# A change to a kernel

A Trainium2 kernel in raw Bass. Each change is traced through the code before it is run; then its result is given, and at the end why.

## The inputs

From the reference program:

~~~python
kernel_name = 'mk_cond_resid_d2_seqx_r4_fb6a28'
~~~

The reference program's inputs, by name, type and shape:

~~~text
x: float32 [4, 512, 256]
cond_1024: float32 [4, 256]
L0_cond_w_q: float32 [256, 256]
L0_cond_b_q: float32 [256]
L0_cond_w_k: float32 [256, 256]
L0_cond_b_k: float32 [256]
L0_cond_w_v: float32 [256, 256]
L0_cond_b_v: float32 [256]
L0_cond_w_o: float32 [256, 256]
L0_cond_b_o: float32 [256]
L0_cond_w_f1: float32 [256, 1024]
L0_cond_b_f1: float32 [1024]
L0_cond_w_f2: float32 [1024, 256]
L0_cond_b_f2: float32 [256]
L0_cond_w_ada: float32 [256, 1536]
L0_cond_b_ada: float32 [1536]
L1_cond_Wx: float32 [256, 1024]
L1_cond_Wh: float32 [256, 1024]
L1_cond_b: float32 [1024]
~~~

## The kernel

This version passes the check below. Parts that the changes do not touch are left out, as marked.

~~~python
import math
from contextlib import ExitStack
import numpy as np
import concourse.bass as bass
from concourse import mybir
F32 = mybir.dt.float32
F16 = mybir.dt.float16
I32 = mybir.dt.int32
ALU = mybir.AluOpType
ACT = mybir.ActivationFunctionType
AX = mybir.AxisListType
B, T, D, H, FF, P = 4, 512, 256, 16, 1024, 128
HD = D // H
KD = D // P
KF = FF // P
NB = T // P
NT = B * NB
HP = H // 2
# ... lines 19 to 26 left out
QK_UP = 256.0
H_UP = 2.0 ** 14
SERIES_BELOW = 0.01
class Chain:
    def __init__(self, eng, sem, held, per_round):
        self.eng, self.sem, self.held, self.per_round, self.base, self.n = eng, sem, held, per_round, 0, 0
    def round(self, number):
        self.base, self.n = (number - 1) * self.per_round, 0
    def link(self, ins):
        self.n += 1
        ins.then_inc(self.sem, 1)
        self.eng.wait_ge(self.sem, self.base + self.n)
# ... lines 39 to 48 stand in the diff
    with ctx:
        def sb(name, shape, dt=F32):
            return ctx.enter_context(nc.sbuf_tensor(name, shape, dt))
# ... lines 52 to 55 left out
        wf2 = sb("wf2", [P, KF, D])
# ... lines 57 to 60 left out
        bf2 = sb("bf2", [P, D])
# ... lines 62 to 72 left out
        kT = sb("kT", [P, B, HP, T], F16)
# ... lines 74 to 83 left out
        big = sb("big", [P, 2, NB, 2 * P])
        wh = big[:, :, :, :].rearrange("p a b c -> p (a b c)").rearrange("p (k n) -> p k n", k=KD)
        place = sb("place", [P, 4 * B * D])
        wqkv = place[:, 0:1536].rearrange("p (k a d) -> p k a d", k=KD, a=3)
        bqkv = place[:, 1536:2304].rearrange("p (a d) -> p a d", a=3)
        lin = place[:, 2304:3072].rearrange("p (a d) -> p a d", a=3)
# ... lines 90 to 102 stand in the diff
        c0T = sb("c0T", [P, KD, B])
        h0c = sb("h0c", [P, GC, B])
# ... lines 105 to 123 left out
        bank = [psum[:, i, :] for i in range(8)]
        pF, pO, pA = bank[5], bank[6], bank[7]
        def x_tile(j, b):
            return xs[:, j % 2, b, :] if isinstance(j, int) else xs[:, bass.ds(j % 2, 1), b, :].rearrange("p o d -> p (o d)")
        def half_words(i):
            return bank[i].bitcast(F16)
# ... lines 130 to 138 left out
        def hold(eng, name, value):
            eng.wait_ge(s[name], value)
            eng.sem_inc(s["held"], 1)
        at = {}
        def num(name, w=1):
            if name not in at:
                at[name] = (sum(v[1] for v in at.values()), w)
                assert sum(v[1] for v in at.values()) <= NUMBERS
            o, w = at[name]
            return sc[:, o:o + w]
# ... lines 149 to 190 left out
        def clip(ch, dst, nsq, w, a, b, done=None):
            g = nc.gpsimd
            ch.link(g.tensor_scalar(a, nsq, TINY, None, ALU.max))
            power(ch, b, a, HALF_DOWN, w)
            last = g.tensor_scalar(dst, b, REACH, 1.0, ALU.mult, ALU.min)
            if done is None:
                ch.link(last)
            else:
# ... lines 199 to 211 stand in the diff
            sp.dma_start(c0, cond).then_inc(s["ld_c"], 16)
            sp.dma_start(wada, w_ada.rearrange("(k p) n -> p k n", p=P)).then_inc(s["ld_c"], 16)
# ... lines 214 to 241 left out
        def _(pool):
# ... lines 243 to 265 left out
            with pool.Fori(0, NT) as k:
                ch.round(k + 2)
                hold(pool, "p_f", k + 1)
                g.tensor_tensor(vs[:, bass.ds(k % B, 1), bass.ds(k // B, 1), :, 0:HD].rearrange("p o r h e -> p (o r h) e"),
                                lin[:, 2, :].rearrange("p (h e) -> p h e", e=HD),
                                num("f", 48)[:, 2 * H:3 * H].unsqueeze(2).to_broadcast([P, H, HD]), ALU.mult).then_inc(s["p_v"], 1)
# ... lines 272 to 280 stand in the diff
                ch.link(g.tensor_tensor(N("cb"), N("ca"), N("n2i"), ALU.mult))
                g.tensor_tensor(N("ar"), N("cb"), N("s1"), ALU.mult).then_inc(s[ar], 1)
                hold(pool, th, n)
# ... lines 284 to 290 left out
                ch.link(g.tensor_scalar(N("ca"), N("cb"), EPS, None, ALU.max))
                power(ch, N("den"), N("ca"), DOWN, w)
                ch.link(g.tensor_tensor(N("al"), N("cd"), N("den"), ALU.mult))
# ... lines 294 to 301 stand in the diff
                n = j + 1
                ch.round(n)
# ... lines 304 to 306 left out
                ch.link(g.tensor_scalar(fr, fr, 1.0 / HEAD, None, ALU.mult))
                ch.link(g.tensor_tensor(num("ha", B * H), fr, fr, ALU.mult))
# ... lines 309 to 335 stand in the diff
                ch.full()
            hold(pool, "p_hk", NT)
# ... lines 338 to 342 left out
        def _(pe):
            mm, tr = nc.tensor.matmul, nc.tensor.transpose
# ... lines 345 to 404 left out
            def q_transposed(n):
                pe.wait_ge(s["t_q"], n)
                for hp in range(HP):
                    last = tr(half_words(3)[:, hp * P:(hp + 1) * P],
                              stack[:, 2 * hp:2 * hp + 2, :, :].rearrange("p h a e -> p (h a e)"), ident16[:])
# ... lines 410 to 416 stand in the diff
                for kc in range(NB):
                    last = mm(bank[2][:, h * (HD + 1):(h + 1) * (HD + 1)], big[:, hp % 2, kc, e * P:(e + 1) * P],
                              vs[:, bass.ds(k % B, 1), kc, h, :].rearrange("p o e -> p (o e)"),
# ... lines 420 to 442 stand in the diff
                if 1 <= t <= B:
                    b = t - 1
# ... lines 445 to 449 left out
                    last.then_inc(s["t_oT"], 1)
                if 2 <= t <= B + 1:
# ... lines 452 to 458 stand in the diff
                        last = mm(bank[3 + b % 2][:, 0:D], uT[:, b % 2, kc, :], wo[:, kc, :], start=kc == 0, stop=kc == KD - 1)
                    last.then_inc(s["t_mo"], 1)
            def pe_norm(n):
                pe.wait_ge(s["t_xn"], n)
                for c in range(KD):
                    last = tr(bank[0][:, c * P:(c + 1) * P], xn[:, c * P:(c + 1) * P], ident[:])
                last.then_inc(s["t_xT"], 1)
            def pe_hidden(n, q, more):
                if q == 0:
                    pe.wait_ge(s["t_us"], n)
# ... lines 469 to 499 stand in the diff
                    last = tr(bank[4][:, c * P:(c + 1) * P], x24[:, b, c * P:(c + 1) * P], ident[:])
                last.then_inc(s["t_XT"], 1)
            def pe_gates(j, b, half):
# ... lines 503 to 507 left out
                for gi in range(GC // 2):
                    c = CHUNK[half * (GC // 2) + gi]
                    for kc in range(KD):
# ... lines 511 to 522 stand in the diff
                                last = mm(gate_cols(bk, gi, 1)[:, 0, :, 0:2],
                                          wh16[:, half, kc, (g0 + gi) * P:(g0 + gi + 1) * P], h16[:, kc, :, :],
                                          start=gi == 0 and kc == 0 and half == 0, stop=gi == ng - 1 and kc == KD - 1 and half == 1,
                                          skip_group_check=True)
# ... lines 527 to 535 left out
            pe.wait_ge(s["p_v"], NT + 1)
# ... lines 537 to 585 stand in the diff
            A = nc.scalar.activation
# ... lines 587 to 599 left out
            def norm_x(k, b, first):
                if not first:
                    act.wait_ge(s["p_xT"], k)
                A(xn[:], xin[:, bass.ds(k, 1), :].rearrange("p o d -> p (o d)") if not first else xin[:, 0, :], ACT.Identity,
                  scale=kap[:, bass.ds(k, 1)] if not first else kap[:, 0:1],
                  bias=kmn[:, bass.ds(k, 1)] if not first else kmn[:, 0:1]).then_inc(s["p_xn"], 1)
                act.wait_ge(s["p_xT"], k + 1)
                for c in range(KD):
                    last = A(uT[:, 0, c, :], bank[0][:, c * P:(c + 1) * P], ACT.Identity,
                             scale=adac[:, KD + c, bass.ds(b, 1)] if not first else adac[:, KD + c, 0:1],
# ... lines 610 to 617 left out
            with act.Fori(0, NT) as k:
# ... lines 619 to 622 left out
                A(num("lss", 51), num("ss", 51), ACT.Ln).then_inc(s["p_ln"], 1)
                act.wait_ge(s["p_ln"], k + 1)
                A(num("rss", 51), num("lss", 51), ACT.Exp, scale=-0.5).then_inc(s["p_r"], 1)
# ... lines 626 to 648 stand in the diff
            def act_heads2(j):
                hold(act, "t_ss", j + 1)
                nc.scalar.preload_act_table_set("natural_log_exp_and_others")
                A(num("lh", B * H), num("mh", B * H), ACT.Ln).then_inc(s["t_lh"], 1)
# ... lines 653 to 655 left out
            def act_project(j, t):
                if 1 <= t <= B:
# ... lines 658 to 661 left out
                    A(uT[:, b % 2, :, :].rearrange("p c t -> p (c t)"), bank[b % 2][:, 0:D], ACT.Copy).then_inc(s["t_oc"], 1)
            def act_squares(j, b, ready, ready_g, done):
# ... lines 664 to 677 stand in the diff
                A(num(f"L{B}", B), num(f"z{B}", B), ACT.Ln).then_inc(s["t_L"], 1)
                nc.scalar.preload_act_table_set("exp_and_others")
            def act_norm(n, b):
                A(xn[:], x24[:, b], ACT.Identity, scale=num("kapw", B)[:, b:b + 1], bias=num("kmnw", B)[:, b:b + 1]).then_inc(s["t_xn"], 1)
            def act_norm2(n, b):
                act.wait_ge(s["t_xT"], n)
                for c in range(KD):
                    last = A(uT[:, 0, c, :], bank[0][:, c * P:(c + 1) * P], ACT.Identity,
                             scale=adac[:, 4 * KD + c, b:b + 1], bias=adac[:, 3 * KD + c, b:b + 1])
# ... lines 687 to 708 stand in the diff
                A(uT[:, b % 2, :, :].rearrange("p c t -> p (c t)"), bank[4][:, 0:D], ACT.Copy).then_inc(s["t_Xc"], 1)
            def act_gates(j, b, half):
                n = B * j + b + 1
                act.wait_ge(s["t_xw"], 2 * n - 1 + half)
                for gi in range(GC // 2):
                    gg = half * (GC // 2) + gi
# ... lines 715 to 723 stand in the diff
                else:
# ... lines 725 to 731 stand in the diff
                A(cmul[:, :, 1], gF[:].rearrange("p (c e) -> p e c", e=3)[:, 2], ACT.Tanh).then_inc(s["l_tF"], 1)
                act.wait_ge(s["l_gO"], m)
# ... lines 734 to 823 stand in the diff
            d.memset(qbd[:], 0.0).then_inc(s["l_init"], 1)
            d.memset(vs[:, :, :, :, HD:HD + 1], 1.0).then_inc(s["l_init"], 1)
# ... lines 826 to 845 left out
            def link(ins):
                nonlocal nv
                nv += 1
                ins.then_inc(s["vchain"], 1)
                v.wait_ge(s["vchain"], nv)
# ... lines 851 to 881 left out
            for g0 in range(GC):
                c = CHUNK[g0]
                src, w = wh[:, :, c * P:(c + 1) * P], tmp[:, 0:KD * P].rearrange("p (k n) -> p k n", k=KD)
# ... lines 885 to 895 left out
            with v.Fori(0, NT) as k:
# ... lines 897 to 936 left out
                d.tensor_copy(kl[:, :, HD:2 * HD], kl[:, :, 0:HD]).then_inc(s["p_hk"], 1)
            def q_twice(k):
# ... lines 939 to 951 stand in the diff
                                    num("rd", H).unsqueeze(2).to_broadcast([P, H, HD]), ALU.mult).then_inc(s["t_o"], 1)
            def dve_heads(j):
                v.wait_ge(s["t_sq"], j + 1)
                d.tensor_reduce(num("ssh", B * H), tmp[:].rearrange("p (h e) -> p h e", e=HD), axis=AX.X, op=ALU.add).then_inc(s["t_s1"], 1)
# ... lines 956 to 960 left out
            def dve_project(j, t):
                if t < B:
                    d.tensor_tensor(ga4[:, t].rearrange("p (h e) -> p h e", e=HD), o4[:, t].rearrange("p (h e) -> p h e", e=HD),
                                    num("fr", B * H)[:, t * H:(t + 1) * H].unsqueeze(2).to_broadcast([P, H, HD]), ALU.mult).then_inc(s["t_op"], 1)
                if 2 <= t:
                    b = t - 2
                    if b == 0 and not isinstance(j, int):
                        v.wait_ge(s["o_free"], j)
                    v.wait_ge(s["t_so"], j + 1)
                    v.wait_ge(s["t_mo"], B * j + b + 1)
                    d.scalar_tensor_tensor(a4[:, b], bank[3 + b % 2][:, 0:D], num("sow", B)[:, b:b + 1], bo[:], ALU.mult, ALU.add).then_inc(s["t_a"], 1)
            def dve_dot(j, b, res, ready, done):
# ... lines 973 to 979 stand in the diff
                d.scalar_tensor_tensor(x24[:, b], ga4[:, b], num("bew", B)[:, b:b + 1], x24[:, b], ALU.mult, ALU.add).then_inc(s[done], 1)
                v.wait_ge(s[done], B * j + b + 1)
            def dve_stats(j, b):
                d.bn_stats(mv6[:], x24[:, b]).then_inc(s["t_s6"], 1)
                hold(v, "t_s6", B * j + b + 1)
                d.bn_aggr(mv4[:, b, :], mv6[:]).then_inc(s["t_st"], 1)
            def dve_hidden(n, b, q):
# ... lines 987 to 999 stand in the diff
                v.wait_ge(s["l_A"], m)
                d.tensor_tensor_scan(gA[:], coef[:].rearrange("p c e -> p (c e)"), pA[:, 0:48], 0.0, ALU.mult, ALU.add).then_inc(s["l_gA"], 1)
                v.wait_ge(s["l_F"], m)
                d.tensor_tensor_scan(gF[:], coef[:, 0:8].rearrange("p c e -> p (c e)"), pF[:, 0:24], 0.0, ALU.mult, ALU.add).then_inc(s["l_gF"], 1)
# ... lines 1004 to 1023 left out
            def dve_out(j):
                v.wait_ge(s["o_free"], j + 1)
                v.wait_ge(s["t_XX"], B * (j + 1))
                for b in range(B):
                    v.wait_ge(s["o_T"], j * B + b + 1)
# ... lines 1029 to 1098 stand in the diff
            v.sem_inc(s["t_r4"], 1)
            whole(0, None)
# ... lines 1101 to 1125 left out
~~~

## The check

Each version is built for the chip and then run in the instruction-level simulator with its race detector on. The run must end, and the outputs must be finite and agree with the reference within bounds. A version can fail by a data race, a semaphore race, a deadlock, NaN or inf, wrong values, a read of memory that it has not written, or a refusal by the build. The simulator fills memory that was never written with NaN and refuses most reads of bytes that still belong to an earlier tile.

## Change 1, to the kernel above

~~~diff
--- before.py
+++ after.py
@@ -39,10 +39,15 @@
         self.eng.sem_inc(self.held, 1)
     def full(self):
         assert self.n == self.per_round, (self.n, self.per_round)
-GAP = 2 * HP + 1
-ATT = B * GAP
 NUMBERS = 1100
-HSLOTS = 10
+PAIR_SLOTS = 2 * HP
+ATT = B * PAIR_SLOTS + 2
+HEADS, HEADS_SUM, HEADS_ROOT, WHOLE, PROJECT = 1, 2, 3, 4, 5
+SQUARES = PROJECT + 3
+TANH, SCALE, SUM, LOG, NORM = SQUARES + 5, SQUARES + 7, SQUARES + 8, SQUARES + 13, SQUARES + 16
+HIDDEN, HIDDEN_SLOTS = NORM + 2, 6
+SECOND = tuple(HIDDEN + HIDDEN_SLOTS * 2 * (p + 1) for p in range(2))
+GATES = (HIDDEN + HIDDEN_SLOTS * B, SECOND[1] + 6)
 def bass_hyperbolic_block_then_lstm(nc, x, cond, w_q, b_q, w_k, b_k, w_v, b_v, w_o, b_o, w_f1, b_f1, w_f2, b_f2,
                                     w_ada, b_ada, w_x, w_h, b_l, out):
     ctx = ExitStack()
@@ -90,13 +95,16 @@
         qk = place[:, 3072:3584].rearrange("p (a d) -> p a d", a=2)
         o4, a4, ga4, x24 = (place[:, i * B * D:(i + 1) * B * D].rearrange("p (b d) -> p b d", b=B) for i in range(4))
         waste = place[:, 0:2 * D]
+        waste2 = place[:, 2 * D:4 * D]
         tmp = sb("tmp", [P, FF])
         xn = sb("xn", [P, D])
         uT = sb("uT", [P, 2, KD, P])
         usq = sb("usq", [P, KD, P])
         fT = sb("fT", [P, KF, P])
         c0B = fT[:, :, :].rearrange("p c t -> p (c t)").rearrange("p (k b t) -> p k b t", k=KD, b=B)
-        stack = sb("stack", [P, H, 2, 2 * HD], F16)
+        words = sb("words", [P, H * 2 * HD])
+        stack = words[:].bitcast(F16).rearrange("p (h a e) -> p h a e", h=H, a=2)
+        spare = words[:, 0:D]
         qbd = sb("qbd", [P, HP, 2 * P], F16)
         sc = sb("sc", [P, NUMBERS])
         c0 = xn[0:B, :]
@@ -199,13 +207,42 @@
                 last.then_inc(done, 1)
         CHUNK = (2, 3, 4, 5, 6, 7, 0, 1)
         UNIT = (0.5,) * 4 + (1.0,) * 2 + (0.5,) * 2
-        GATES = ((pA, 4, 4, "l_A"), (pF, 0, 2, "l_F"), (pO, 2, 2, "l_O"))
+        GATE_BANKS = ((pA, 4, 4, "l_A"), (pF, 0, 2, "l_F"), (pO, 2, 2, "l_O"))
         def gate_cols(bk, g0, n):
             return bk[:, g0 * 12:(g0 + n) * 12].rearrange("p (g b e) -> p g b e", b=B, e=3)
         WLOADS = 8
-        BLOCK_LINKS = 84
+        BLOCK_LINKS = 105
         def carried(j, q):
             return (j - 1) * P + q + 1
+        def along_attention(eng, j, step, work):
+            for q in range(2):
+                if step:
+                    step(carried(j, q), q)
+                work(B * j, q, False)
+            with eng.Fori(0, B - 1) as b:
+                base = None if step is None else eng.snap(carried(j, b * PAIR_SLOTS))
+                first = None if step is None else eng.snap(b * PAIR_SLOTS)
+                for q in range(2, PAIR_SLOTS + 2):
+                    if step:
+                        step(base + q, first + q)
+                    work(B * j + b, q, False)
+            for q in range(2, PAIR_SLOTS + 2):
+                i = (B - 1) * PAIR_SLOTS + q
+                if step:
+                    step(carried(j, i), i)
+                work(B * j + B - 1, q, True)
+        class Slots:
+            def __init__(self, j, step):
+                self.j, self.step, self.i = j, step, ATT
+            def until(self, slot):
+                end = min(ATT + slot, P)
+                assert self.i <= end or end == P
+                while self.i < end:
+                    if self.step:
+                        self.step(carried(self.j, self.i), self.i)
+                    self.i += 1
+            def rest(self):
+                self.until(P)
         block = ctx.enter_context(nc.Block())
         @block.sync
         def _(sp):
@@ -272,9 +309,10 @@
                 hold(pool, "p_ns", k + 2)
                 clip(ch, num("su"), num("nu"), 1, num("ca"), num("cb"), s["p_su"])
                 ch.full()
-            def mobius(ch, n, nsq_x, th, ar, ab):
-                w = B
-                N = lambda name: num(name + "w", w)
+            def mobius(ch, n, b0, b1, nsq_x, th, ar, ab):
+                w = b1 - b0
+                N = lambda name: num(name + "w", B)[:, b0:b1]
+                nsq_x = nsq_x[:, b0:b1]
                 clip(ch, N("s1"), N("n1"), w, N("ca"), N("cb"))
                 ch.link(g.tensor_scalar(N("ca"), N("n2"), TINY, None, ALU.max))
                 power(ch, N("n2i"), N("ca"), HALF_DOWN, w)
@@ -294,8 +332,8 @@
                 ch.link(g.tensor_scalar(N("cb"), nsq_x, -1.0, 1.0, ALU.mult, ALU.add))
                 ch.link(g.tensor_tensor(N("cc"), N("cb"), N("fac"), ALU.mult))
                 g.tensor_tensor(N("be"), N("cc"), N("den"), ALU.mult).then_inc(s[ab], 1)
-            def gate_rows(ready, which, j, done):
-                for b in range(B):
+            def gate_rows(ready, which, j, b0, b1, done):
+                for b in range(b0, b1):
                     hold(pool, ready, B * j + b + 1)
                     g.tensor_tensor(ga4[:, b], a4[:, b], gates[:, which, b, :], ALU.mult).then_inc(s[done], 1)
             def pool_block(ch, j):
@@ -309,27 +347,36 @@
                 g.tensor_tensor(num("hc", B * H), num("ha", B * H), num("ssh", B * H), ALU.mult).then_inc(s["t_f"], 1)
                 hold(pool, "t_tot", n)
                 clip(ch, num("sow", B), num("now", B), B, num("caw", B), num("cbw", B), s["t_so"])
-                gate_rows("t_a", 0, j, "t_ga")
+                gate_rows("t_a", 0, j, 0, B, "t_ga")
                 ch.link(g.tensor_copy(num("xqw", B), xsq[:, bass.ds(B * j, B)] if not isinstance(j, int) else xsq[:, 0:B]))
                 hold(pool, "t_n", B * n)
                 hold(pool, "t_xa", B * n)
-                mobius(ch, n, num("xqw", B), "t_th", "t_ar", "t_ab")
+                mobius(ch, n, 0, B, num("xqw", B), "t_th", "t_ar", "t_ab")
                 hold(pool, "t_st", B * n)
                 to_ratio(ch, B, mv4[:, :, 0], mv4[:, :, 1], num("x2q", B), s["t_z"])
                 hold(pool, "t_z", n)
                 hold(pool, "t_L", n)
                 to_norm(ch, B, mv4[:, :, 0], mv4[:, :, 1], num("kapw", B), num("kmnw", B), s["t_km"])
-                for b in range(B):
+                def cut_back(b):
                     hold(pool, "t_ns", B * j + b + 1)
                     c1 = slice(b, b + 1)
                     clip(ch, num("suw", B)[:, c1], num("nuw", B)[:, c1], 1, num("ca"), num("cb"), s["t_fs"])
-                hold(pool, "t_sqf", 2 * B * n)
-                ch.link(g.tensor_tensor(num("nfw", B), num("nf0w", B), num("nf1w", B), ALU.add))
-                clip(ch, num("sfw", B), num("nfw", B), B, num("caw", B), num("cbw", B), s["t_sf"])
-                gate_rows("t_a2", 1, j, "t_ga2")
-                hold(pool, "t_n3", B * n)
-                hold(pool, "t_xa2", B * n)
-                mobius(ch, n, num("x2q", B), "t_th2", "t_ar2", "t_ab2")
+                cut_back(0)
+                cut_back(1)
+                for p in range(2):
+                    b0, b1 = 2 * p, 2 * p + 2
+                    pair = slice(b0, b1)
+                    hold(pool, "t_sqf", 2 * (B * j + b1))
+                    ch.link(g.tensor_tensor(num("nfw", B)[:, pair], num("nf0w", B)[:, pair], num("nf1w", B)[:, pair], ALU.add))
+                    clip(ch, num("sfw", B)[:, pair], num("nfw", B)[:, pair], 2, num("caw", B)[:, pair], num("cbw", B)[:, pair], s["t_sf"])
+                    if p == 0:
+                        cut_back(2)
+                    gate_rows("t_a2", 1, j, b0, b1, "t_ga2")
+                    hold(pool, "t_n3", B * j + b1)
+                    hold(pool, "t_xa2", B * j + b1)
+                    mobius(ch, 2 * j + p + 1, b0, b1, num("x2q", B), "t_th2", "t_ar2", "t_ab2")
+                    if p == 0:
+                        cut_back(3)
                 for b in range(B):
                     hold(pool, "t_X", B * j + b + 1)
                     g.tensor_copy(x_tile(j, b), x24[:, b]).then_inc(s["t_XX"], 1)
@@ -410,7 +457,7 @@
                 last.then_inc(s["t_qT"], 1)
             def weighted(k, hp, e):
                 if e == 0:
-                    pe.wait_ge(s["t_E"], HP * k + hp + 1)
+                    pe.wait_ge(s["t_E"], HP * k + hp + 2)
                     if hp == 0:
                         pe.wait_ge(s["t_o"], k + 1)
                 h = 2 * hp + e
@@ -420,23 +467,23 @@
                               start=kc == 0, stop=kc == NB - 1, skip_group_check=True)
                 if e == 1:
                     last.then_inc(s["t_AV"], 1)
-            def pe_attention(k, q):
+            def scores(k, hp):
+                if hp in (0, HP // 2):
+                    pe.wait_ge(s["t_qc"], 4 * k + (2 if hp == 0 else 4))
+                pe.wait_ge(s["t_E"], HP * k + hp + 1)
+                for kc in range(NB):
+                    last = mm(bank[kc // 2][:, (kc % 2) * 2 * P:(kc % 2 + 1) * 2 * P],
+                              kT[:, bass.ds(k % B, 1), hp, kc * P:(kc + 1) * P].rearrange("p o t -> p (o t)"),
+                              qbd[:, hp, :], start=True, stop=True, skip_group_check=True)
+                last.then_inc(s["t_S"], 1)
+            def pe_attention(k, q, block_ends):
                 hp = q // 2
-                if q == 0:
-                    pe.wait_ge(s["t_qc"], 2 * (k + 1))
                 if q % 2 == 0 and hp < HP:
-                    if hp > 0:
-                        pe.wait_ge(s["t_E"], HP * k + hp)
-                    for kc in range(NB):
-                        last = mm(bank[kc // 2][:, (kc % 2) * 2 * P:(kc % 2 + 1) * 2 * P],
-                                  kT[:, bass.ds(k % B, 1), hp, kc * P:(kc + 1) * P].rearrange("p o t -> p (o t)"),
-                                  qbd[:, hp, :], start=True, stop=True,
-                                  skip_group_check=True)
-                    last.then_inc(s["t_S"], 1)
-                if q % 2 == 1:
-                    weighted(k, hp, 0)
-                elif q > 0:
-                    weighted(k, hp - 1, 1)
+                    scores(k, hp)
+                if q == PAIR_SLOTS and not block_ends:
+                    scores(k + 1, 0)
+                if q >= 2:
+                    weighted(k, hp - 1, q % 2)
                 if q == 3:
                     q_transposed(k + 2)
             def pe_project(j, t):
@@ -452,7 +499,7 @@
                     b = t - 2
                     pe.wait_ge(s["t_oc"], B * j + b + 1)
                     if b == 0:
-                        pe.wait_ge(s["t_qc"], 2 * (B * j + B + 1))
+                        pe.wait_ge(s["t_qc"], 4 * (B * j + B + 1))
                     if b >= 2:
                         pe.wait_ge(s["t_a"], B * j + b - 1)
                     for kc in range(KD):
@@ -469,31 +516,30 @@
                     for c in range(KD):
                         last = mm(bank[2][:, 0:1], usq[:, c, :], ones[:, 0:1], start=c == 0, stop=c == KD - 1)
                     last.then_inc(s["t_nm"], 1)
-                if q < 4:
-                    half, kc = q // 2, q % 2
+                for part in ((0,), (1, 2), (3,), (), (), ())[q]:
+                    half, kc = part // 2, part % 2
                     last = mm(bank[half][:, :], uT[:, 0, kc, :], wf1[:, kc, half * 512:(half + 1) * 512],
                               start=kc == 0, stop=kc == KD - 1)
                     if kc == KD - 1:
                         last.then_inc(s["t_m1"], 1)
-                if q in (3, 4):
-                    half = q - 3
+                if q in (2, 3):
+                    half = q - 2
                     pe.wait_ge(s["t_f1"], 2 * n - 1 + half)
                     for c in range(KF // 2):
                         cc = half * (KF // 2) + c
                         last = tr(bank[2 + half][:, c * P:(c + 1) * P], tmp[:, cc * P:(cc + 1) * P], ident[:])
                     last.then_inc(s["t_fT"], 1)
-                if q >= 4:
-                    if q == 4:
-                        pe.wait_ge(s["t_fc"], 2 * n - 1)
-                        pe.wait_ge(s["t_r4"], n)
-                    for kc in ((0, 1), (2, 3, 4), (5, 6, 7))[q - 4]:
-                        if kc == 4:
-                            pe.wait_ge(s["t_fc"], 2 * n)
-                        last = mm(bank[4][:, 0:D], fT[:, kc, :], wf2[:, kc, :], start=kc == 0, stop=kc == KF - 1)
-                if q == 6:
+                if q == 3:
+                    pe.wait_ge(s["t_fc"], 2 * n - 1)
+                    pe.wait_ge(s["t_r4"], n)
+                for kc in ((), (), (), (0, 1), (2, 3, 4), (5, 6, 7))[q]:
+                    if kc == KF // 2:
+                        pe.wait_ge(s["t_fc"], 2 * n)
+                    last = mm(bank[4][:, 0:D], fT[:, kc, :], wf2[:, kc, :], start=kc == 0, stop=kc == KF - 1)
+                if q == 4 and more:
+                    pe_norm(n + 1)
+                if q == 5:
                     last.then_inc(s["t_m2"], 1)
-                    if more:
-                        pe_norm(n + 1)
             def pe_gates_T(n, b):
                 pe.wait_ge(s["t_X"], n)
                 for c in range(KD):
@@ -511,12 +557,12 @@
                         last = mm(bank[half + 2 * (b % 2)][:, gi * P:(gi + 1) * P], wx[:, kc, c * P:(c + 1) * P], uT[:, b % 2, kc, :],
                                   start=kc == 0, stop=kc == KD - 1, skip_group_check=True)
                 last.then_inc(s["t_xw"], 1)
-                if half == 1 and b < B - 1:
+                if half == 1 and b % 2 == 0:
                     pe_gates_T(n + 1, b + 1)
-            def pe_step(m):
+            def pe_step(m, i):
                 pe.wait_ge(s["l_x"], m)
                 pe.wait_ge(s["l_lo"], m)
-                for bk, g0, ng, made in GATES:
+                for bk, g0, ng, made in GATE_BANKS:
                     for gi in range(ng):
                         for kc in range(KD):
                             for half in range(2):
@@ -537,49 +583,32 @@
             pe.wait_ge(s["l_init"], 2)
             q_transposed(1)
             def whole(j, step):
-                with pe.Fori(0, B) as b:
-                    base = None if step is None else pe.snap(carried(j, b * GAP))
-                    for q in range(GAP):
-                        if step:
-                            step(base + q)
-                        pe_attention(B * j + b, q)
-                at_slot = ATT
-                def slot():
-                    nonlocal at_slot
-                    if step and at_slot < P - 1:
-                        step(carried(j, at_slot))
-                    at_slot += 1
-                for _ in range(3):
-                    slot()
+                along_attention(pe, j, step, pe_attention)
+                at = Slots(j, step)
                 for t in range(B + 2):
-                    slot()
+                    at.until(PROJECT + t)
                     pe_project(j, t)
-                for _ in range(12):
-                    slot()
-                slot()
+                at.until(NORM + 1)
                 pe_norm(B * j + 1)
                 for b in range(B):
-                    for q in range(7):
-                        slot()
+                    for q in range(HIDDEN_SLOTS):
+                        at.until(HIDDEN + b * HIDDEN_SLOTS + q)
                         pe_hidden(B * j + b + 1, q, b < B - 1)
-                for _ in range(HSLOTS):
-                    slot()
-                pe_gates_T(B * j + 1, 0)
-                for b in range(B):
-                    for half in range(2):
-                        slot()
-                        pe_gates(j, b, half)
+                for p in range(2):
+                    at.until(GATES[p])
+                    pe_gates_T(B * j + 2 * p + 1, 2 * p)
+                    for i in range(4):
+                        at.until(GATES[p] + 1 + i)
+                        pe_gates(j, 2 * p + i // 2, i % 2)
                 pe.wait_ge(s["t_xc"], 2 * B * (j + 1))
-                if step:
-                    while at_slot < P - 1:
-                        slot()
-                    step(carried(j, P - 1))
+                at.rest()
+            pe.sem_inc(s["t_AV"], 2)
             whole(0, None)
             with pe.Fori(1, NB) as j:
                 whole(j, pe_step)
                 pe_out(j - 1)
             with pe.Fori((NB - 1) * P + 1, NB * P + 1) as m:
-                pe_step(m)
+                pe_step(m, None)
             pe_out(NB - 1)
         @block.scalar
         def _(act):
@@ -626,23 +655,29 @@
                 act.wait_ge(s["p_kT"], k + 2)
                 A(kT[:, bass.ds(k % B, 1), :, bass.ds(k // B * P, P)].rearrange("p o h t -> p (o h) t"),
                   half_words(5)[:, 0:HP * P].rearrange("p (h t) -> p h t", h=HP), ACT.Copy).then_inc(s["p_kc"], 1)
-            def q_blocks(n, e):
+            def q_blocks(n, e, part):
                 act.wait_ge(s["t_qT"], n)
-                r = slice(64 * e, 64 * e + 64)
-                A(qbd[r, :, e * P:(e + 1) * P],
-                  half_words(3)[r, 0:HP * P].rearrange("p (h t) -> p h t", h=HP), ACT.Copy).then_inc(s["t_qc"], 1)
-            def act_attention(k, q):
+                r, pairs = slice(64 * e, 64 * e + 64), slice(part * HP // 2, (part + 1) * HP // 2)
+                A(qbd[r, pairs, e * P:(e + 1) * P],
+                  half_words(3)[r, 0:HP * P].rearrange("p (h t) -> p h t", h=HP)[:, pairs, :], ACT.Copy).then_inc(s["t_qc"], 1)
+            def exps(k, hp):
+                act.wait_ge(s["t_AV"], HP * k + hp + 1)
+                act.wait_ge(s["t_S"], HP * k + hp + 1)
+                for half in range(2):
+                    last = A(big[:, hp % 2, 2 * half:2 * half + 2, :].rearrange("p a b -> p (a b)"), bank[half],
+                             ACT.Exp, scale=1.0 / (math.sqrt(HD) * QK_UP * QK_UP))
+                last.then_inc(s["t_E"], 1)
+            def act_attention(k, q, block_ends):
                 hp = q // 2
-                if q % 2 == 0 and hp < HP:
-                    act.wait_ge(s["t_S"], HP * k + hp + 1)
-                    if hp >= 2:
-                        act.wait_ge(s["t_AV"], HP * k + hp - 1)
-                    for half in range(2):
-                        last = A(big[:, hp % 2, 2 * half:2 * half + 2, :].rearrange("p a b -> p (a b)"), bank[half],
-                                 ACT.Exp, scale=1.0 / (math.sqrt(HD) * QK_UP * QK_UP))
-                    last.then_inc(s["t_E"], 1)
-                if q >= GAP - 2:
-                    q_blocks(k + 2, q - (GAP - 2))
+                if q % 2 == 1 and hp < HP:
+                    exps(k, hp)
+                if q == PAIR_SLOTS + 1 and not block_ends:
+                    exps(k + 1, 0)
+                if q in (HP, HP + 2):
+                    q_blocks(k + 2, (q - HP) // 2, 0)
+                if q == PAIR_SLOTS:
+                    q_blocks(k + 2, 0, 1)
+                    q_blocks(k + 2, 1, 1)
             def act_heads(j):
                 act.wait_ge(s["t_o"], B * (j + 1) + 1)
                 A(tmp[:], o4[:, :, :].rearrange("p b d -> p (b d)"), ACT.Square).then_inc(s["t_sq"], 1)
@@ -664,14 +699,14 @@
                 if b > 0:
                     act.wait_ge(s[done], B * j + b)
                 act.wait_ge(s[ready], B * j + b + 1)
-                A(waste[:, 0:D], a4[:, b], ACT.Square, accum_out=num("n1w", B)[:, b:b + 1])
+                A(waste2[:, 0:D], a4[:, b], ACT.Square, accum_out=num("n1w", B)[:, b:b + 1])
                 act.wait_ge(s[ready_g], B * j + b + 1)
-                A(waste[:, D:2 * D], ga4[:, b], ACT.Square, accum_out=num("n2w", B)[:, b:b + 1]).then_inc(s[done], 1)
-            def act_tanh(j, ready, done):
-                act.wait_ge(s[ready], j + 1)
-                A(num("thw", B), num("arw", B), ACT.Tanh).then_inc(s[done], 1)
-            def act_scaled(j, b, ready, src, done):
-                act.wait_ge(s[ready], j + 1)
+                A(waste2[:, D:2 * D], ga4[:, b], ACT.Square, accum_out=num("n2w", B)[:, b:b + 1]).then_inc(s[done], 1)
+            def act_tanh(n, b0, b1, ready, done):
+                act.wait_ge(s[ready], n)
+                A(num("thw", B)[:, b0:b1], num("arw", B)[:, b0:b1], ACT.Tanh).then_inc(s[done], 1)
+            def act_scaled(n, b, ready, src, done):
+                act.wait_ge(s[ready], n)
                 A(x24[:, b], src, ACT.Copy, scale=num("alw", B)[:, b:b + 1]).then_inc(s[done], 1)
             def act_log(j):
                 act.wait_ge(s["t_z"], j + 1)
@@ -687,22 +722,27 @@
                 last.then_inc(s["t_uT"], 1)
                 act.wait_ge(s["t_uT"], n)
                 A(usq[:, :, :], uT[:, 0, :, :], ACT.Square).then_inc(s["t_us"], 1)
+            def f1_square(n, b, half):
+                if b > 0 or half > 0:
+                    act.wait_ge(s["t_sqf"], 2 * (n - 1) + half)
+                act.wait_ge(s["t_f1"], 2 * n - 1 + half)
+                A(waste, tmp[:, half * 512:(half + 1) * 512], ACT.Square,
+                  accum_out=num(f"nf{half}w", B)[:, b:b + 1]).then_inc(s["t_sqf"], 1)
+            def f1_columns(n, half):
+                act.wait_ge(s["t_fT"], 2 * n - 1 + half)
+                A(fT[:, half * (KF // 2):(half + 1) * (KF // 2), :].rearrange("p c t -> p (c t)"), bank[2 + half],
+                  ACT.Copy).then_inc(s["t_fc"], 1)
             def act_hidden(n, b, q, more):
-                if q in (2, 4):
-                    half = q // 2 - 1
-                    if b > 0 or half > 0:
-                        act.wait_ge(s["t_sqf"], 2 * (n - 1) + half)
-                    act.wait_ge(s["t_f1"], 2 * n - 1 + half)
-                    A(waste, tmp[:, half * 512:(half + 1) * 512], ACT.Square,
-                      accum_out=num(f"nf{half}w", B)[:, b:b + 1]).then_inc(s["t_sqf"], 1)
-                if q in (3, 4):
-                    half = q - 3
-                    act.wait_ge(s["t_fT"], 2 * n - 1 + half)
-                    A(fT[:, half * (KF // 2):(half + 1) * (KF // 2), :].rearrange("p c t -> p (c t)"), bank[2 + half],
-                      ACT.Copy).then_inc(s["t_fc"], 1)
+                if q == 2:
+                    f1_square(n, b, 0)
+                    if more:
+                        act_norm(n + 1, b + 1)
+                if q == 3:
+                    f1_columns(n, 0)
+                    f1_square(n, b, 1)
+                if q == 4:
+                    f1_columns(n, 1)
                 if q == 5 and more:
-                    act_norm(n + 1, b + 1)
-                if q == 6 and more:
                     act_norm2(n + 1, b + 1)
             def act_gates_T(n, b):
                 act.wait_ge(s["t_XT"], n)
@@ -715,9 +755,9 @@
                     dst = (xw[:, bass.ds(j % 2 * P, P), gg, b] if not isinstance(j, int) else xw[:, 0:P, gg, b])
                     last = A(dst, bank[half + 2 * (b % 2)][:, gi * P:(gi + 1) * P], ACT.Identity, scale=UNIT[gg], bias=blc2[:, gg:gg + 1])
                 last.then_inc(s["t_xc"], 1)
-                if half == 1 and b < B - 1:
+                if half == 1 and b % 2 == 0:
                     act_gates_T(n + 1, b + 1)
-            def put_xw(i, counted):
+            def put_xw(i):
                 two = psum[:, 5:7, 0:24].rearrange("p a (c e) -> p a c e", e=3)[:, :, :, 2]
                 if isinstance(i, int):
                     fo, gi_ = xw[:, i, 0:4, :], xw[:, i, 4:8, :]
@@ -725,7 +765,7 @@
                     fo, gi_ = (xw[:, bass.ds(i, 1), a:a + 4, :].rearrange("p o g b -> p (o g) b") for a in (0, 4))
                 A(two, fo.rearrange("p (a c) b -> p a (c b)", a=2), ACT.Copy)
                 A(gate_cols(pA, 0, 4)[:, :, :, 2].rearrange("p g b -> p (g b)"), gi_.rearrange("p g b -> p (g b)"), ACT.Copy).then_inc(s["l_x"], 1)
-            def act_step(m):
+            def act_step(m, i):
                 act.wait_ge(s["l_gA"], m)
                 A(tA[:], gA[:].rearrange("p (c e) -> p e c", e=3)[:, 2], ACT.Tanh).then_inc(s["l_tA"], 1)
                 act.wait_ge(s["l_gF"], m)
@@ -734,90 +774,69 @@
                 A(tO[:], gO[:].rearrange("p (c e) -> p e c", e=3)[:, 2], ACT.Tanh).then_inc(s["l_tO"], 1)
                 act.wait_ge(s["l_c"], m)
                 A(tC[:], cnew[:, :, 3], ACT.Tanh).then_inc(s["l_tC"], 1)
-                put_xw(m % (2 * P), True)
+                put_xw(m % (2 * P))
             act.wait_ge(s["l_init"], 2)
-            for e in range(2):
-                q_blocks(1, e)
+            for part in range(2):
+                for e in range(2):
+                    q_blocks(1, e, part)
+            act.sem_inc(s["t_E"], 1)
             nc.scalar.preload_act_table_set("exp_and_others")
             def whole(j, step):
-                with act.Fori(0, B) as b:
-                    base = None if step is None else act.snap(carried(j, b * GAP))
-                    for q in range(GAP):
-                        if step:
-                            step(base + q)
-                        act_attention(B * j + b, q)
-                at_slot = ATT
-                def slot():
-                    nonlocal at_slot
-                    if step and at_slot < P - 1:
-                        step(carried(j, at_slot))
-                    at_slot += 1
-                slot()
+                along_attention(act, j, step, act_attention)
+                at = Slots(j, step)
+                at.until(HEADS)
                 act_heads(j)
-                slot()
-                slot()
+                at.until(HEADS_ROOT)
                 act_heads2(j)
-                for t in range(B + 2):
-                    slot()
+                for t in range(1, B + 4):
+                    at.until(PROJECT + t)
                     act_project(j, t)
-                    if t >= 4:
-                        act_squares(j, t - 4, "t_a", "t_ga", "t_n")
-                slot()
-                act_squares(j, 2, "t_a", "t_ga", "t_n")
-                slot()
-                act_squares(j, 3, "t_a", "t_ga", "t_n")
-                for _ in range(2):
-                    slot()
-                act_tanh(j, "t_ar", "t_th")
-                for _ in range(2):
-                    slot()
+                    if PROJECT + t >= SQUARES and PROJECT + t - SQUARES < B:
+                        act_squares(j, PROJECT + t - SQUARES, "t_a", "t_ga", "t_n")
+                at.until(TANH)
+                act_tanh(j + 1, 0, B, "t_ar", "t_th")
                 for b in range(B):
-                    if b % 2 == 0:
-                        slot()
-                    act_scaled(j, b, "t_ab", x_tile(j, b), "t_w")
-                for _ in range(2):
-                    slot()
+                    at.until(SCALE + b // 2)
+                    act_scaled(j + 1, b, "t_ab", x_tile(j, b), "t_w")
+                at.until(LOG)
                 act_log(j)
-                for _ in range(2):
-                    slot()
+                at.until(NORM)
                 act.wait_ge(s["t_km"], j + 1)
                 act_norm(B * j + 1, 0)
-                slot()
+                at.until(NORM + 1)
                 act_norm2(B * j + 1, 0)
+                def second(p, slot):
+                    n, b0 = 2 * j + p + 1, 2 * p
+                    if slot in (1, 2):
+                        act_squares(j, b0 + slot - 1, "t_a2", "t_ga2", "t_n3")
+                    if slot == 4:
+                        act_tanh(n, b0, b0 + 2, "t_ar2", "t_th2")
+                    if slot == 6:
+                        for b in (b0, b0 + 1):
+                            act_scaled(n, b, "t_ab2", x24[:, b], "t_w2")
                 for b in range(B):
-                    for q in range(7):
-                        slot()
+                    for q in range(HIDDEN_SLOTS):
+                        slot = HIDDEN + b * HIDDEN_SLOTS + q
+                        at.until(slot)
                         act_hidden(B * j + b + 1, b, q, b < B - 1)
-                slot()
-                slot()
-                for b in range(B):
-                    if b % 2 == 0:
-                        slot()
-                    act_squares(j, b, "t_a2", "t_ga2", "t_n3")
-                slot()
-                act_tanh(j, "t_ar2", "t_th2")
-                for _ in range(2):
-                    slot()
-                for b in range(B):
-                    act_scaled(j, b, "t_ab2", x24[:, b], "t_w2")
-                for _ in range(HSLOTS - 7):
-                    slot()
-                act_gates_T(B * j + 1, 0)
-                for b in range(B):
-                    for half in range(2):
-                        slot()
-                        act_gates(j, b, half)
-                if step:
-                    while at_slot < P - 1:
-                        slot()
-                    step(carried(j, P - 1))
+                        second(0, slot - SECOND[0])
+                for slot in range(GATES[0], GATES[1] + 5):
+                    at.until(slot)
+                    second(1, slot - SECOND[1])
+                    for p in range(2):
+                        i = slot - GATES[p]
+                        if i == 0:
+                            act_gates_T(B * j + 2 * p + 1, 2 * p)
+                        if 1 <= i <= 4:
+                            act_gates(j, 2 * p + (i - 1) // 2, (i - 1) % 2)
+                at.rest()
             whole(0, None)
             act.wait_ge(s["l_x0"], 1)
-            put_xw(0, True)
+            put_xw(0)
             with act.Fori(1, NB) as j:
                 whole(j, act_step)
             with act.Fori((NB - 1) * P + 1, NB * P + 1) as m:
-                act_step(m)
+                act_step(m, None)
         @block.vector
         def _(v):
             d = nc.vector
@@ -939,13 +958,13 @@
                 for dup in range(2):
                     last = d.tensor_copy(stack[:, :, dup, :], qhl[:, bass.ds(k, 1), :, :].rearrange("p o h e -> p (o h) e"))
                 last.then_inc(s["t_q"], 1)
-            def dve_attention(k, q):
-                if q == 1:
+            def dve_attention(k, q, block_ends):
+                if q == 2:
                     v.wait_ge(s["t_qT"], k + 1)
                     q_twice((k + 1) % NT)
-                if q == GAP - 1:
+                if q == PAIR_SLOTS + 1:
                     o3 = bank[2][:, 0:H * (HD + 1)].rearrange("p (h e) -> p h e", e=HD + 1)
-                    v.wait_ge(s["t_AV"], HP * (k + 1))
+                    v.wait_ge(s["t_AV"], HP * (k + 1) + 2)
                     d.reciprocal(num("rd", H), o3[:, :, HD]).then_inc(s["t_r"], 1)
                     v.wait_ge(s["t_r"], k + 1)
                     d.tensor_tensor(o4[:, bass.ds(k % B, 1), :].rearrange("p o (h e) -> p (o h) e", e=HD), o3[:, :, 0:HD],
@@ -973,7 +992,7 @@
                 if b > 0:
                     v.wait_ge(s[done], B * j + b)
                 v.wait_ge(s[ready], B * j + b + 1)
-                d.scalar_tensor_tensor(tmp[:, 0:D], res, 1.0, ga4[:, b], ALU.mult, ALU.mult,
+                d.scalar_tensor_tensor(spare, res, 1.0, ga4[:, b], ALU.mult, ALU.mult,
                                        accum_out=num("xaw", B)[:, b:b + 1]).then_inc(s[done], 1)
             def dve_sum(j, b, ready, done):
                 v.wait_ge(s[ready], B * j + b + 1)
@@ -987,13 +1006,13 @@
                 if q == 0:
                     v.wait_ge(s["t_nm"], n)
                     d.tensor_copy(num("nuw", B)[:, b:b + 1], bank[2][:, 0:1]).then_inc(s["t_ns"], 1)
-                if q in (1, 3):
-                    half = q // 2
+                if q in (1, 2):
+                    half = q - 1
                     v.wait_ge(s["t_fs"], n)
                     v.wait_ge(s["t_m1"], 2 * n - 1 + half)
                     d.scalar_tensor_tensor(tmp[:, half * 512:(half + 1) * 512], bank[half], num("suw", B)[:, b:b + 1],
                                            bf1[:, half * 512:(half + 1) * 512], ALU.mult, ALU.add).then_inc(s["t_f1"], 1)
-                if q == 6:
+                if q == 5:
                     v.wait_ge(s["t_m2"], n)
                     d.tensor_copy(a4[:, b], bank[4][:, 0:D]).then_inc(s["t_r4"], 1)
             def dve_step(m, i):
@@ -1029,70 +1048,47 @@
                     d.scalar_tensor_tensor(ot[:, b * D:(b + 1) * D], bank[b][:, 0:D], 1.0 / H_UP, x_tile(j, b),
                                            ALU.mult, ALU.add).then_inc(s["o_s"], 1)
             def whole(j, step):
-                with v.Fori(0, B) as b:
-                    base = None if step is None else v.snap(carried(j, b * GAP))
-                    first = None if step is None else v.snap(b * GAP)
-                    for q in range(GAP):
-                        if step:
-                            step(base + q, first + q)
-                        dve_attention(B * j + b, q)
-                at_slot = ATT
-                def slot():
-                    nonlocal at_slot
-                    if step and at_slot < P - 1:
-                        step(carried(j, at_slot), at_slot)
-                    at_slot += 1
-                slot()
-                slot()
+                along_attention(v, j, step, dve_attention)
+                at = Slots(j, step)
+                at.until(HEADS_SUM)
                 dve_heads(j)
-                slot()
+                at.until(WHOLE)
                 dve_whole(j)
-                for t in range(B + 2):
-                    slot()
-                    dve_project(j, t)
-                    if t == 4:
+                for t in range(B + 4):
+                    at.until(PROJECT + t)
+                    if t < B + 2:
+                        dve_project(j, t)
+                    if PROJECT + t == SQUARES:
                         v.wait_ge(s["ld_xs"], 16 * (j + 1))
-                    if t >= 4:
-                        dve_dot(j, t - 4, x_tile(j, t - 4), "t_ga", "t_xa")
-                for b in (2, 3):
-                    slot()
-                    dve_dot(j, b, x_tile(j, b), "t_ga", "t_xa")
-                for _ in range(4):
-                    slot()
+                    if 0 <= PROJECT + t - SQUARES < B:
+                        dve_dot(j, PROJECT + t - SQUARES, x_tile(j, PROJECT + t - SQUARES), "t_ga", "t_xa")
                 for b in range(B):
-                    slot()
+                    at.until(SUM + b)
                     dve_sum(j, b, "t_w", "t_x2")
                     dve_stats(j, b)
-                for _ in range(3):
-                    slot()
+                def second(p, slot):
+                    n, tiles = 2 * j + p + 1, (2 * p, 2 * p + 1)
+                    if slot == 0:
+                        v.wait_ge(s["t_sf"], n)
+                        for b in tiles:
+                            v.wait_ge(s["t_r4"], B * j + b + 2)
+                            d.scalar_tensor_tensor(a4[:, b], a4[:, b], num("sfw", B)[:, b:b + 1], bf2[:], ALU.mult, ALU.add).then_inc(s["t_a2"], 1)
+                    if slot in (1, 2):
+                        dve_dot(j, tiles[slot - 1], x24[:, tiles[slot - 1]], "t_ga2", "t_xa2")
+                    if slot == 6:
+                        for b in tiles:
+                            dve_sum(j, b, "t_w2", "t_x3")
+                            d.tensor_tensor(x24[:, b], x24[:, b], x_tile(j, b), ALU.add).then_inc(s["t_X"], 1)
                 for b in range(B):
-                    for q in range(7):
-                        slot()
+                    for q in range(HIDDEN_SLOTS):
+                        slot = HIDDEN + b * HIDDEN_SLOTS + q
+                        at.until(slot)
                         dve_hidden(B * j + b + 1, b, q)
-                slot()
-                v.wait_ge(s["t_sf"], j + 1)
-                for b in range(B):
-                    if b == 2:
-                        slot()
-                    v.wait_ge(s["t_r4"], B * j + b + 2)
-                    d.scalar_tensor_tensor(a4[:, b], a4[:, b], num("sfw", B)[:, b:b + 1], bf2[:], ALU.mult, ALU.add).then_inc(s["t_a2"], 1)
-                for b in range(B):
-                    if b % 2 == 0:
-                        slot()
-                    dve_dot(j, b, x24[:, b], "t_ga2", "t_xa2")
-                for _ in range(4):
-                    slot()
-                for b in range(B):
-                    if b % 2 == 0:
-                        slot()
-                    dve_sum(j, b, "t_w2", "t_x3")
-                    d.tensor_tensor(x24[:, b], x24[:, b], x_tile(j, b), ALU.add).then_inc(s["t_X"], 1)
-                for _ in range(HSLOTS - 10 + 8):
-                    slot()
-                if step:
-                    while at_slot < P - 1:
-                        slot()
-                    step(carried(j, P - 1), P - 1)
+                        second(0, slot - SECOND[0])
+                for slot in range(GATES[0], GATES[1] + 5):
+                    at.until(slot)
+                    second(1, slot - SECOND[1])
+                at.rest()
             v.wait_ge(s["p_kT"], NT + 1)
             q_twice(0)
             v.sem_inc(s["t_o"], 1)
~~~

### Trace

1. Hunks in order.
- Constants: blocks of 16 slots, ATT = 66, named slots PROJECT 5, SQUARES 8, TANH 13, SCALE 15, SUM 16, LOG 21, NORM 24, HIDDEN 26 (6 slots each), SECOND (38, 50), GATES (50, 56).
- Buffers: `waste2 = place[:, 2 * D:4 * D]`; `words` backs `stack` and `spare`.
- BLOCK_LINKS 84 to 105; `along_attention`, `Slots`.
- Pool: mobius, clip and gates of the second half run per pair of tiles (t_sf, t_ar2, t_th2, t_ab2 count twice per j); `cut_back` interleaved.
- PE: `scores` split off, t_E and t_AV offset by 1 and 2, t_qc four per block; hidden packed into 6 slots; gates per pair.
- Act: `exps`, quartered `q_blocks`, squares into `waste2`, `second`.
- DVE: `spare` for dots, `second`, hidden at q 0, 1, 2, 5.

2. Slots. q = 0, 1 give 0, 1; b = 0 gives 2..17; b = 1 gives 18..33; the last gives 48+2..48+17 = 65. ATT = 66 fits. The last named slot is 60, and `at.until(60)` ends at 126, below P = 128; `rest` runs to 127. Every m is stepped once per engine.

3. Links. Printed mobius: clip 3, max, power, cb = 6; after `hold(pool, th, n)` seven omitted lines; then max, power, al, cb, cc = 5. If each omitted line is a link and power is one link, mobius is 18. The extra pair adds 1 (add) + 2 (clip with done) + 18 = 21, and 84 + 21 = 105. The constant agrees.

4. Attention semaphores. After `exps(k,hp)` t_E is 8k+hp+2. `scores(k,hp)` waits 8k+hp+1, so banks 0 and 1 are read out. `weighted(k,hp,0)` waits 8k+hp+2, its own exps. After `weighted(k,hp,1)` t_AV is 8k+hp+3; `exps(k,hp)` waits 8k+hp+1, which is weighted(k,hp-2), the last reader of `big[:, hp % 2]`. For exps(k+1,0) this is 8k+9 = weighted(k,6). DVE waits 8(k+1)+2 = weighted(k,7). All match, and for k = 0 the initial incs 1 and 2 cover the first waits.

5. t_qc. Start gives 4; q = 8 and 10 give 5, 6; q = 16 gives 7, 8. scores(1,0) waits 6, scores(1,4) waits 8. Is qbd overwritten too soon? At q = 8 Act has waited t_S for hp 3 (q = 7), so pairs 0..3 are read; at q = 16 it has waited for hp 7. Bank 3: q_transposed(k+3) follows scores(k+1,1), which waits for exps(k+1,0), issued behind the q = 16 copies on Act; the Trainium skill states that Act is strict FIFO. At the last block `exps` moves to q = 1 of the next j. No cycle: each wait points to an earlier or same slot.

6. `spare` overlays stack. The last q_transposed of the block is at PE q = 3, and DVE has waited t_AV of q = 17 before its first dot. `words` holds 512 fp32 = 1024 fp16 = 16·2·32. It closes.

7. `waste2` is columns 512..1023 of `place`. o4 is columns 0..1023, so waste2[:, 0:D] is o4[:, 2] and waste2[:, D:2D] is o4[:, 3]. Who still reads o4? `dve_project(j, t)` reads `o4[:, t]` for t < 4, so o4[:, 3] at slot 8. Act at slot 8 (t = 3) runs `act_squares(j, 0, ...)`: it waits t_a ≥ 4j+1 and writes o4[:, 2], then waits t_ga ≥ 4j+1 and writes o4[:, 3].
- o4[:, 2] is read by DVE at t = 2 ahead of the t_a increment of that same t. Ordered.
- o4[:, 3] is read by DVE at t = 3, after that t_a increment. t_ga ≥ 4j+1 comes from Pool `hold(pool, ready, B * j + b + 1)` with b = 0, so it implies only t_a ≥ 4j+1. The printed waits do not cover the read of o4[:, 3]. Act's project for t = 3 handles b = 2; its wait is in an omitted line, and only tile 2's transposition is needed there. The earlier order ran squares 0 at t = 4, behind tile 3's copy, and used o4[:, 0:2].
So on the printed lines this write and the DVE read are unordered.

8. Pair semaphores. n = 2j+p+1 for t_sf, t_ar2, t_th2, t_ab2 on Pool, Act and DVE. Pool p = 0 holds t_sqf 2(4j+2), from Act at slot 35; DVE waits t_sf at slot 38, having made t_ns 4j+3 first in that slot. cut_back(3) follows mobius p = 0, which needs t_th2 at Act slot 42; DVE needs t_fs 4j+4 at slot 45. No cycle.

9. Bank 4. PE writes tile 3's second hidden product to bank 4 at q = 3..5, slots 47..49, with t_m2 on the last. DVE reads it at q = 5: `v.wait_ge(s["t_m2"], n)`, `d.tensor_copy(a4[:, b], bank[4][:, 0:D]).then_inc(s["t_r4"], 1)`. Next PE runs, at slot 50, `pe_gates_T(B * j + 1, 0)`: `pe.wait_ge(s["t_X"], n)` and `last = tr(bank[4]...)`. Does t_X ≥ 4j+1 order this behind the DVE read?
- t_X 4j+1 is now made in `second(0, 6)`, slot 44, before DVE reaches slot 49. Formerly every t_X came after all hidden tiles had been read.
- PE waits t_r4 ≥ n only at q = 3 of `pe_hidden`; for tile 3 that is n = 4j+4, which with the initial inc means tile 2's read. The read of tile 3 makes 4j+5, and nothing waits for it on PE before the transposes.
- For j = 0 no step intervenes. For j ≥ 1 `pe_step` at slot 50 waits l_lo m and l_x m, made by the previous step, ahead of DVE's slot 49 work.
So PE may write bank 4 right behind its own last matmul, while DVE, released by t_m2, reads the same bank and quadrants. The Trainium skill's PSUM page says that a TensorE write and a VectorE access to one bank and quadrant at once is a collision, an error with wrong data. With t_X long satisfied, the transposes follow the matmul closely, at the time the DVE copy starts.

10. The rest of the gates. pe_gates_T for the odd tile follows half 1 of the even tile as before. Banks 0..3 for gates b = 0, 1 start at slot 51; tile 3's f1 reads (DVE slots 45, 46) are behind t_f1, and its fT copies behind t_fc, which PE waited for. These close.

11. Weighing. Two unordered pairs stand: Act's square overwriting o4[:, 3] against DVE's normalisation at slot 8, met first in program order, and PE's transposes into bank 4 against DVE's copy of tile 3 at slot 49. The second rests wholly on printed waits and occurs already in `whole(0, None)` with almost no time between the accesses. Attention counts and pair counts hold, so no deadlock is expected earlier. The forecast is a data race.

Verdict before the run: it fails with a data race (chance of passing: 5 in 100).

### Result

The version failed with a data race.

~~~text
RaceCondition: Single-core race (core 0)
WRITE(place) without proper synchronization with prior op READ(place) which is DVE instruction #455, but this WRITE is only synchronized with DVE instructions through #454.
Prior Instruction I-11256 : DVE TensorTensor out=[dt.float32@place_set+2816:[[4096, 128], [1, 256]]] in=[dt.float32@place_set+768:[[4096, 128], [1, 256]], dt.float32@sc_set+324:[[1100, 128], [1, 16], [0, 16]]] op=AluOpType.mult  update:S[s_t_op]++1
Current Instruction I-7636 : ACT Activation wait:S[s_t_ga]>=1 out=[dt.float32@place_set+768:[[4096, 128], [1, 256]], dt.float32@sc_set+560:[[1100, 128], [1, 1]]] in=[dt.float32@place_set+2048:[[4096, 128], [1, 256]], 0, 1, 0] func=ActivationFunctionType.Square  update:S[s_t_n]++1
~~~

## Trying a fix

Step 7 found it: Act's Square, released by `t_ga` ≥ 1, writes `place` from 768, which is `o4[:, 3]`, before DVE #455, the read that increments `t_op`, is known done. Act needs all `t_op` increments of j. Step 9's unguarded bank 4 needs tile 3's `t_r4`.

~~~diff
--- before.py
+++ after.py
@@ -597,4 +597,5 @@
                 for p in range(2):
                     at.until(GATES[p])
+                    pe.wait_ge(s["t_r4"], B * (j + 1) + 1)
                     pe_gates_T(B * j + 2 * p + 1, 2 * p)
                     for i in range(4):
@@ -793,4 +794,5 @@
                     act_project(j, t)
                     if PROJECT + t >= SQUARES and PROJECT + t - SQUARES < B:
+                        act.wait_ge(s["t_op"], B * (j + 1))
                         act_squares(j, PROJECT + t - SQUARES, "t_a", "t_ga", "t_n")
                 at.until(TANH)
~~~

DVE issues the fourth `t_op` before its slot 8 waits, so Act's wait orders the square without a cycle. `t_r4` reaches 4j+5 at DVE slot 49 and needs only `t_m2`, which PE has already made. Later increments of both counts follow the counted ones on DVE. No link or space is added. The remaining risk is another conflict from the tighter schedule that rests on left-out lines, so a pass is likely but not sure. Chance of passing: 73 in 100.

The patched version passed the check.

The run confirms that the patched version passes the check; it was not run on a chip. The patch cures the reported race. Waiting for the fourth `t_op` also holds back the square into `waste2[:, 0:D]`, which did not need it, so its overlap with the read of `o4[:, 3]` is given up. The repeats for later tiles and for p = 1 add nothing. The `t_r4` hunk was not tested alone, so it is not proven.

## Why change 1 failed

The rule, seen in the code and the message, is that a wait covers only what precedes its increment. In the earlier kernel the scratch was `o4[:, 0:2]`, whose reads at t = 0 and 1 precede every `t_a` of that j, so the waits on `t_a` and `t_ga` were enough.

On a chip nothing orders the pair either. DVE's read is issued soon after `t_a`, while Act must wait for Pool and do one square first, so whether data would be lost depends on timing (not run).

The trace in hindsight. The forecast before the run was right, and step 7 decided it. The slots (60, 126), the link count 84 + 21 = 105 and the t_E, t_AV and t_qc values recount correctly. Step 3 rested on seven omitted lines, and step 9's claim about `l_lo` for j ≥ 1 on omitted DVE lines. The result settles the doubt of step 7. Step 9's second fault was not reported, but the patched version adds `pe.wait_ge(s["t_r4"], B * (j + 1) + 1)`, the 4j+5 that the step named as missing, so it does not have that fault; no run shows what the check would say without that wait. The passing run also supports step 8's finding of no deadlock.

To carry over. When scratch is moved onto a dead-looking slice of a shared buffer, or its first write is scheduled earlier, check that the waits ahead of the write, directly or through a chain over other engines, cover the last read of that exact slice. When a producer is moved earlier, check which bank releases its late increment used to imply.
